# A change to a kernel

A Trainium2 kernel in Tile. Each change is traced through the code before it is run; then its result is given, and at the end why.

## The inputs

The reference program's inputs, by name, type and shape:

~~~text
L0_attn_x: float32 [4, 512, 256]
L0_attn_wq: float32 [2048, 256]
L0_attn_wk: float32 [512, 256]
L0_attn_wv: float32 [512, 256]
L0_attn_wo: float32 [256, 2048]
L0_attn_key_weights: float32 [16]
L0_ffn_router_w: float32 [256, 8]
L0_ffn_router_b: float32 [8]
L0_ffn_expert_w: float32 [8, 256, 256]
L0_ffn_expert_b: float32 [8, 256]
L0_ffn_proj_w: float32 [256, 256]
L0_ffn_proj_b: float32 [256]
L0_ffn_norm_w: float32 [256]
~~~

## The kernel

This version passes the check below.

~~~python
import math
from contextlib import ExitStack
import concourse.bass as bass
import concourse.tile as tile
from concourse import mybir
from concourse.masks import make_causal_mask, make_identity, make_upper_triangular
from concourse._compat import with_exitstack
F32 = mybir.dt.float32
I32 = mybir.dt.int32
AF = mybir.ActivationFunctionType
ALU = mybir.AluOpType
AX = mybir.AxisListType
P = 128
B = 4
S = 512
D = 256
H = 16
KV = 4
G = H // KV
HD = 128
E = 8
NC = D // P
NT = S // P
HALF = HD // 2
BL = 32
NB = P // BL
PARTS = ((0, 1), (2,), (3,))
GB = 2
NK = GB * NT
SLOTS = 2 * NK + E - 1
PAIRS = (SLOTS + 1) // 2
LN_EPS = 1e-5
RMS_EPS = 1e-6
LOWEST = -3.0e38
def macaron_kernel(outer: tile.TileContext, *args):
    outer.close()
    outer.compile()
    with tile.TileContext(outer.nc, schedule_with_timeline_sim=True) as tc:
        macaron(tc, *args)
@with_exitstack
def macaron(ctx: ExitStack, tc: tile.TileContext, x, wq, wk, wv, wo, key_weights, router_w, router_b,
                   expert_w, expert_b, proj_w, proj_b, norm_w, cos, sin, ramp, out):
    nc = tc.nc
    const = ctx.enter_context(tc.tile_pool(name="const", bufs=1))
    work = ctx.enter_context(tc.tile_pool(name="work", bufs=2))
    small = ctx.enter_context(tc.tile_pool(name="small", bufs=3))
    psum = ctx.enter_context(tc.tile_pool(name="psum", bufs=2, space=bass.MemoryType.PSUM))
    dram = ctx.enter_context(tc.tile_pool(name="dram", bufs=1, space=bass.MemoryType.DRAM))
    xs = [const.tile([P, NT, D], F32, tag=f"x{b}", name=f"x{b}") for b in range(B)]
    rw = const.tile([P, NC, E], F32, tag="rw", name="rw")
    rb = const.tile([P, E], F32, tag="rb", name="rb")
    rmp = const.tile([P, E], F32, tag="rmp", name="rmp")
    pw = const.tile([P, NC, D], F32, tag="pw", name="pw")
    pb = const.tile([P, D], F32, tag="pb", name="pb")
    nw = const.tile([P, D], F32, tag="nw", name="nw")
    wq_sb = const.tile([P, NC, H * HD], F32, tag="wq", name="wq_sb")
    wk_sb = const.tile([P, NC, KV * HD], F32, tag="wk", name="wk_sb")
    wv_sb = const.tile([P, NC, KV * HD], F32, tag="wv", name="wv_sb")
    wo_sb = const.tile([P, H, D], F32, tag="wo", name="wo_sb")
    kws = const.tile([P, H], F32, tag="kws", name="kws")
    cos_sb = const.tile([P, S], F32, tag="cos", name="cos_sb")
    sin_sb = const.tile([P, S], F32, tag="sin", name="sin_sb")
    def load_x(b):
        nc.sync.dma_start(xs[b], x[b * S : (b + 1) * S, :].rearrange("(t p) d -> p t d", p=P))
    load_x(0)
    nc.scalar.dma_start(rw, router_w.rearrange("(c p) e -> p c e", p=P))
    nc.scalar.dma_start(rb, router_b.partition_broadcast(P))
    nc.scalar.dma_start(rmp, ramp.partition_broadcast(P))
    places = [
        const.tile([P, NB * sum(t + 1 for t in ts), G * BL], F32, tag=f"turned{i}", name=f"turned{i}")
        for i, ts in enumerate(PARTS)
    ]
    def experts(who, bias_queue):
        room = [places[2][:, :8, :], places[2][:, 8:, :], places[0][:, :8, :], places[1][:, :8, :]]
        ews = [r.rearrange("p (e c h) x -> p e c (h x)", e=2, c=NC) for r in room]
        eb = work.tile([P, E, D], F32, tag="prT", name=f"eb_{who}")
        for j in range(4):
            for c in range(NC):
                e = 2 * j
                nc.sync.dma_start(
                    ews[j][:, :, c, :],
                    expert_w[e : e + 2, c * P : (c + 1) * P, :].rearrange("e p f -> p e f"),
                )
        bias_queue.dma_start(
            eb.rearrange("p e f -> p (e f)"), expert_b.rearrange("e f -> (e f)").partition_broadcast(P)
        )
        return ews, eb
    dense = {0: experts(0, nc.scalar)}
    nc.scalar.dma_start(pw, proj_w.rearrange("(c p) f -> p c f", p=P))
    nc.scalar.dma_start(pb, proj_b.partition_broadcast(P))
    nc.scalar.dma_start(nw, norm_w.partition_broadcast(P))
    for b in range(1, B):
        load_x(b)
    nc.sync.dma_start(wk_sb, wk.rearrange("(c p) n -> p c n", p=P))
    nc.sync.dma_start(wv_sb, wv.rearrange("(c p) n -> p c n", p=P))
    nc.sync.dma_start(cos_sb, cos)
    nc.sync.dma_start(sin_sb, sin)
    nc.sync.dma_start(kws, key_weights.partition_broadcast(P))
    nc.sync.dma_start(wq_sb, wq.rearrange("(c p) n -> p c n", p=P))
    nc.sync.dma_start(wo_sb, wo)
    wb = dram.tile([E, P, NC + 1, D], F32, tag="wb", name="wb")
    for i in range(E // 2):
        nc.sync.dma_start(
            wb[2 * i : 2 * i + 2, :, :NC, :].rearrange("e p c f -> p e (c f)"),
            dense[0][0][i].rearrange("p e c f -> p e (c f)"),
        )
    nc.sync.dma_start(wb[:, :, NC, :].rearrange("e p f -> p e f"), dense[0][1])
    ident = const.tile([P, P], F32, tag="ident", name="ident")
    make_identity(nc, ident)
    mask = const.tile([P, S], F32, tag="mask", name="mask")
    nc.gpsimd.memset(mask[:, : S - BL], 0.0)
    for a in range(NB):
        make_causal_mask(nc, mask[a * BL : (a + 1) * BL, S - BL :], mask_val=LOWEST)
    mhalf = const.tile([P, NT], F32, tag="mhalf", name="mhalf")
    nc.gpsimd.memset(mhalf, -0.5)
    before = const.tile([P, P], F32, tag="before", name="before")
    make_upper_triangular(nc, before, val=1.0, diag=False)
    ones = const.tile([P, P], F32, tag="ones", name="ones")
    nc.gpsimd.memset(ones, 1.0)
    tri = const.tile([P, E, E], F32, tag="tri", name="tri")
    nc.gpsimd.memset(tri, 1.0)
    nc.gpsimd.affine_select(
        out=tri, in_=tri, compare_op=ALU.is_gt, fill=0.0, base=0, pattern=[[1, E], [-1, E]], channel_multiplier=0
    )
    count = const.tile([P, P], F32, tag="count", name="count")
    nc.gpsimd.iota(count, pattern=[[1, P]], base=0, channel_multiplier=0, allow_small_or_imprecise_dtypes=True)
    tens = const.tile([P, NK], F32, tag="tens", name="tens")
    nc.gpsimd.iota(tens, pattern=[[P, NK]], base=0, channel_multiplier=0, allow_small_or_imprecise_dtypes=True)
    token = const.tile([P, NK], F32, tag="token", name="token")
    nc.gpsimd.iota(token, pattern=[[P, NK]], base=0, channel_multiplier=1, allow_small_or_imprecise_dtypes=True)
    nc.gpsimd.tensor_scalar_mul(nw, nw, 0.5)
    nc.gpsimd.tensor_scalar_mul(kws, kws, 1.0 / math.sqrt(HD))
    def layernorm(b, xn, who):
        mv = small.tile([P, NT, 2], F32, tag="mv", name=f"mv_{who}")
        rstd = small.tile([P, NT], F32, tag="rstd", name=f"rstd_{who}")
        for t in range(NT):
            st = small.tile([P, nc.vector.BN_STATS_DIM], F32, tag="st", name=f"st_{who}_{t}")
            nc.vector.bn_stats(st, xs[b][:, t, :])
            nc.vector.bn_aggr(mv[:, t, :], st)
        nc.gpsimd.tensor_scalar_add(rstd, mv[:, :, 1], LN_EPS)
        nc.gpsimd.tensor_tensor(rstd, rstd, mhalf, ALU.pow)
        yield
        for t in range(NT):
            nc.vector.tensor_scalar(
                xn[:, t, :], xs[b][:, t, :], mv[:, t, 0:1], rstd[:, t : t + 1], ALU.subtract, ALU.mult
            )
        yield
    def transposed(xn, xnT, who):
        for c in range(NC):
            pt = psum.tile([P, S], F32, tag="pt", name=f"ptx_{who}_{c}")
            for t in range(NT):
                nc.tensor.transpose(pt[:, t * P : (t + 1) * P], xn[:, t, c * P : (c + 1) * P], ident)
            nc.scalar.copy(xnT[c], pt)
    def ffn_route(f, b, group=None):
        who = f"f{f}_{b}"
        k = NT * (b - group.first) if group else 0
        if group:
            xn = work.tile([P, NT, D], F32, tag="xf", name=f"xn_{who}", bufs=1)
            xnT = [work.tile([P, 2, NC, P], F32, tag="xT", name=f"xnT_{who}_{c}") for c in range(NC)]
            xnT = [a.rearrange("p a c q -> p (a c q)") for a in xnT]
        else:
            both = work.tile([P, 2, NT * D], F32, tag="v", name=f"xn_{who}")
            xn = both[:, 0, :].rearrange("p (t d) -> p t d", d=D)
            xnT = [both[:, 1, c * S : (c + 1) * S] for c in range(NC)]
        yield from layernorm(b, xn, who)
        transposed(xn, xnT, who)
        if group:
            rows = slice(k * P, (k + NT) * P)
            nc.gpsimd.dma_start(group.xn[rows, :].rearrange("(t p) d -> p t d", p=P), xn)
        yield
        pl = psum.tile([P, NT, E], F32, tag="pj", name=f"pl_{who}")
        for t in range(NT):
            for c in range(NC):
                nc.tensor.matmul(
                    pl[:, t, :], xnT[c][:, t * P : (t + 1) * P], rw[:, c, :], start=(c == 0), stop=(c == NC - 1)
                )
        yield
        def st8(n):
            return small.tile([P, NT, E], F32, tag=n, name=f"{n}_{who}", bufs=1)
        def st1(n):
            return small.tile([P, NT], F32, tag=n, name=f"{n}_{who}", bufs=1)
        def wide(a):
            return a.unsqueeze(2).to_broadcast([P, NT, E])
        ramp_b = rmp.unsqueeze(1).to_broadcast([P, NT, E])
        def pick(values, n):
            top, last = st1(f"top{n}"), st1(f"last{n}")
            hit = group.hits[:, n - 1, k : k + NT, :] if group else st8(f"hit{n}")
            nc.vector.tensor_reduce(top, values, AX.X, ALU.max)
            nc.vector.tensor_tensor(hit, values, wide(top), ALU.is_equal)
            nc.vector.tensor_tensor(hit, hit, ramp_b, ALU.mult)
            nc.vector.tensor_reduce(last, hit, AX.X, ALU.max)
            nc.vector.tensor_tensor(hit, hit, wide(last), ALU.is_equal)
            return top, hit
        lg, rest = st8("lg"), st8("rest")
        nc.vector.tensor_tensor(lg, pl, rb.unsqueeze(1).to_broadcast([P, NT, E]), ALU.add)
        top1, hit1 = pick(lg, 1)
        nc.vector.scalar_tensor_tensor(rest, hit1, LOWEST, lg, ALU.mult, ALU.add)
        top2, hit2 = pick(rest, 2)
        e2, w1 = st1("e2"), st1("w1")
        nc.vector.tensor_tensor(e2, top2, top1, ALU.subtract)
        nc.scalar.activation(e2, e2, AF.Exp)
        for t in range(NT):
            nc.gpsimd.tensor_tensor(xn[:, t, :], xn[:, t, :], pb, ALU.add)
        yield
        nc.vector.tensor_scalar_add(w1, e2, 1.0)
        nc.vector.reciprocal(w1, w1)
        if group:
            nc.vector.tensor_scalar_mul(group.w[:, 0, k : k + NT], w1, 0.5)
            nc.vector.tensor_tensor(group.w[:, 1, k : k + NT], e2, group.w[:, 0, k : k + NT], ALU.mult)
            nc.vector.tensor_tensor(group.both[:, k : k + NT, :], hit1, hit2, ALU.add)
            for i in range(k, k + NT):
                nc.gpsimd.tensor_tensor(group.above[:, i + 1, :], group.above[:, i, :], group.both[:, i, :], ALU.add)
            nc.gpsimd.dma_start(group.res[rows, :].rearrange("(t p) d -> p t d", p=P), xn)
            return
        fw = st8("fw")
        nc.vector.tensor_tensor(e2, e2, w1, ALU.mult)
        nc.vector.tensor_tensor(hit1, hit1, wide(w1), ALU.mult)
        nc.vector.tensor_tensor(hit2, hit2, wide(e2), ALU.mult)
        nc.vector.tensor_tensor(fw, hit1, hit2, ALU.add)
        dense_routed[f, b] = xn, xnT, fw
    def ffn_experts(f, b, t, routed, weights):
        _, xnT, fw = routed
        ews, eb = weights
        who = f"f{f}_{b}_{t}"
        acc = work.tile([P, 2, D], F32, tag="ga", name=f"acc_{who}")[:, 0, :]
        for j in range(E // 2):
            ph = psum.tile([P, 2, D], F32, tag="sc", name=f"ph_{who}_{j}", bufs=3)
            for c in range(NC):
                nc.tensor.matmul(
                    ph, xnT[c][:, t * P : (t + 1) * P], ews[j][:, :, c, :],
                    start=(c == 0), stop=(c == NC - 1),
                )
            h = work.tile([P, 2, D], F32, tag="h", name=f"h_{who}_{j}")
            nc.vector.tensor_tensor(h, ph, eb[:, 2 * j : 2 * j + 2, :], ALU.add)
            s = work.tile([P, 2, D], F32, tag="tb", name=f"s_{who}_{j}", bufs=3)
            nc.scalar.activation(s, h, AF.Silu)
            for i in range(2):
                e = 2 * j + i
                if e == 0:
                    nc.vector.tensor_scalar_mul(acc, s[:, i, :], fw[:, t, 0:1])
                else:
                    nc.vector.scalar_tensor_tensor(acc, s[:, i, :], fw[:, t, e : e + 1], acc, ALU.mult, ALU.add)
        return acc
    class Group:
        def __init__(self, f, first):
            self.f, self.first = f, first
            self.xn = dram.tile([NK * P, D], F32, tag=f"xn{f}", name=f"xn_dram{f}")
            self.res = dram.tile([NK * P, D], F32, tag=f"res{f}", name=f"res{f}")
            self.rows = dram.tile([SLOTS * P, D], F32, tag=f"rows{f}", name=f"rows{f}")
            def kept(shape, n, dtype=F32):
                return small.tile(shape, dtype, tag=n, name=f"{n}_{f}", bufs=1)
            self.hits = kept([P, 2, NK, E], "hits")
            self.both = kept([P, NK, E], "both")
            self.above = kept([P, NK + 1, E], "above")
            self.w = kept([P, 2, NK], "w")
            self.slot = kept([P, 2, NK], "slot", I32)
            self.source = kept([P, SLOTS], "source", I32)
            self.expert = kept([1, SLOTS], "expert", I32)
            nc.gpsimd.memset(self.above[:, 0, :], 0.0)
    def ffn_slots(g):
        f = g.f
        def tmp(shape, n, dtype=F32):
            return small.tile(shape, dtype, tag=n, name=f"{n}_{f}", bufs=1)
        def wide(shape, n):
            return work.tile(shape, F32, tag="pr", name=f"{n}_{f}", bufs=5)
        rank = psum.tile([P, NK + 1, E], F32, tag="pj", name=f"rank_{f}")
        nc.tensor.matmul(rank[:, :NK, :], ones, g.above[:, :NK, :], start=True, stop=False)
        nc.tensor.matmul(rank[:, :NK, :], before, g.both, start=False, stop=True)
        nc.tensor.matmul(rank[:, NK, :], ones, g.above[:, NK, :], start=True, stop=True)
        yield
        more = wide([P, E, NK], "more")
        nc.vector.tensor_tensor(
            more, rank[:, NK, :].unsqueeze(2).to_broadcast([P, E, NK]),
            tens.unsqueeze(1).to_broadcast([P, E, NK]), ALU.is_gt,
        )
        tiles, base = tmp([P, E], "tiles"), tmp([P, E], "base")
        nc.vector.tensor_reduce(tiles, more, AX.X, ALU.add)
        sums = wide([P, E, E], "lower")
        nc.vector.tensor_tensor(sums, tiles.unsqueeze(1).to_broadcast([P, E, E]), tri, ALU.mult)
        nc.vector.tensor_reduce(base, sums, AX.X, ALU.add)
        pos = wide([P, NK, E], "pos")
        nc.vector.scalar_tensor_tensor(
            pos, base.unsqueeze(1).to_broadcast([P, NK, E]), float(P), rank[:, :NK, :], ALU.mult, ALU.add
        )
        sel = wide([P, 2, NK, E], "sel")
        for i in range(2):
            nc.vector.tensor_tensor(sel[:, i], g.hits[:, i], pos, ALU.mult)
        slot = tmp([P, 2, NK], "slotf")
        nc.vector.tensor_reduce(slot, sel, AX.X, ALU.add)
        nc.vector.tensor_copy(g.slot, slot)
        yield
        upto = wide([P, SLOTS, E], "upto")[0:1]
        nc.vector.tensor_tensor(
            upto, base[0:1, :].unsqueeze(1).to_broadcast([1, SLOTS, E]),
            count[0:1, :SLOTS].unsqueeze(2).to_broadcast([1, SLOTS, E]), ALU.is_le,
        )
        number = tmp([P, SLOTS], "number")[0:1]
        nc.vector.tensor_reduce(number, upto, AX.X, ALU.add)
        nc.vector.tensor_scalar_add(g.expert, number, -1.0)
        tile_i, place_i = tmp([P, 2, NK], "tilei", I32), tmp([P, 2, NK], "placei", I32)
        nc.vector.tensor_single_scalar(tile_i, g.slot, 7, ALU.logical_shift_right)
        nc.vector.tensor_single_scalar(place_i, g.slot, P - 1, ALU.bitwise_and)
        tile_f, place_f = tmp([P, 2, NK], "tilef"), tmp([P, 2, NK], "placef")
        nc.vector.tensor_copy(tile_f, tile_i)
        nc.vector.tensor_copy(place_f, place_i)
        yield
        source = psum.tile([P, SLOTS], F32, tag="pt", name=f"source_{f}")
        for i in range(2):
            inn = work.tile([P, NK, SLOTS], F32, tag="h", name=f"inn_{f}_{i}")
            nc.vector.tensor_tensor(
                inn, count[:, :SLOTS].unsqueeze(1).to_broadcast([P, NK, SLOTS]),
                tile_f[:, i, :].unsqueeze(2).to_broadcast([P, NK, SLOTS]), ALU.is_equal,
            )
            nc.vector.tensor_tensor(inn, inn, token.unsqueeze(2).to_broadcast([P, NK, SLOTS]), ALU.mult)
            for j in range(GB):
                at = work.tile([P, NT, P], F32, tag="pr", name=f"at_{f}_{i}_{j}", bufs=5)
                nc.vector.tensor_tensor(
                    at, count.unsqueeze(1).to_broadcast([P, NT, P]),
                    place_f[:, i, j * NT : (j + 1) * NT].unsqueeze(2).to_broadcast([P, NT, P]), ALU.is_equal,
                )
                for t in range(NT):
                    k = j * NT + t
                    nc.tensor.matmul(
                        source, at[:, t, :], inn[:, k, :], start=(i == 0 and k == 0), stop=(i == 1 and k == NK - 1)
                    )
                yield
        nc.vector.tensor_copy(g.source, source)
    def slots_pair(g, p):
        n = min(2, SLOTS - 2 * p)
        who = f"{g.f}_{p}"
        wts = []
        xg = work.tile([P, 2, D], F32, tag="xg", name=f"xg_{who}")
        for m in range(n):
            i = 2 * p + m
            e = nc.sync.value_load(g.expert[0:1, i : i + 1], min_val=0, max_val=E - 1)
            wt = work.tile([P, 1, NC + 1, D], F32, tag="wt", name=f"wt_{who}_{m}", bufs=4)
            nc.sync.dma_start(wt, wb[bass.DynSlice(e, 1)].rearrange("e p c f -> p e c f"))
            wts.append(wt)
            nc.gpsimd.indirect_dma_start(
                xg[:, m, :], None, g.xn[:, :], bass.IndirectOffsetOnAxis(ap=g.source[:, i : i + 1], axis=0)
            )
        yield
        yield
        pt = psum.tile([P, 2, NC, P], F32, tag="pt", name=f"ptg_{who}")
        for m in range(n):
            for c in range(NC):
                nc.tensor.transpose(pt[:, m, c, :], xg[:, m, c * P : (c + 1) * P], ident)
        xT = work.tile([P, 2, NC, P], F32, tag="xT", name=f"xT_{who}", bufs=2)
        nc.scalar.copy(xT[:, :n], pt[:, :n])
        yield
        ph = psum.tile([P, 2, D], F32, tag="pt", name=f"phg_{who}")
        h = work.tile([P, 2, D], F32, tag="h", name=f"hg_{who}")
        for m in range(n):
            for c in range(NC):
                nc.tensor.matmul(ph[:, m, :], xT[:, m, c, :], wts[m][:, 0, c, :], start=(c == 0), stop=(c == NC - 1))
        for m in range(n):
            nc.vector.tensor_tensor(h[:, m, :], ph[:, m, :], wts[m][:, 0, NC, :], ALU.add)
        s = work.tile([P, 2, D], F32, tag="tb", name=f"sg_{who}", bufs=3)
        nc.scalar.activation(s[:, :n], h[:, :n], AF.Tanh, scale=0.5)
        yield
        nc.vector.scalar_tensor_tensor(h[:, :n], s[:, :n], 1.0, h[:, :n], ALU.add, ALU.mult)
        yield
        nc.sync.dma_start(g.rows[2 * p * P : (2 * p + n) * P, :].rearrange("(m p) d -> p m d", p=P), h[:, :n])
    def combine(g, k):
        who = f"{g.f}_{k}"
        ga = work.tile([P, 2, D], F32, tag="ga", name=f"ga_{who}")
        for i in range(2):
            nc.gpsimd.indirect_dma_start(
                ga[:, i, :], None, g.rows[:, :], bass.IndirectOffsetOnAxis(ap=g.slot[:, i, k : k + 1], axis=0)
            )
        yield
        yield
        yield
        acc = ga[:, 0, :]
        nc.vector.tensor_scalar_mul(acc, acc, g.w[:, 0, k : k + 1])
        nc.vector.scalar_tensor_tensor(acc, ga[:, 1, :], g.w[:, 1, k : k + 1], acc, ALU.mult, ALU.add)
        res = work.tile([P, D], F32, tag="res", name=f"res_{who}")
        nc.gpsimd.dma_start(res, g.res[k * P : (k + 1) * P, :])
        yield
        yield from ffn_finish(g.f, g.first + k // NT, k % NT, res, acc)
    def ffn_finish(f, b, t, y, acc):
        who = f"f{f}_{b}_{t}"
        pt = psum.tile([P, NC, P], F32, tag="pt", name=f"ptc_{who}")
        for c in range(NC):
            nc.tensor.transpose(pt[:, c, :], acc[:, c * P : (c + 1) * P], ident)
        accT = work.tile([P, NC, P], F32, tag="accT", name=f"accT_{who}", bufs=1)
        nc.scalar.copy(accT, pt)
        yield
        po = psum.tile([P, D], F32, tag="pj", name=f"po_{who}")
        for c in range(NC):
            nc.tensor.matmul(po, accT[:, c, :], pw[:, c, :], start=(c == 0), stop=(c == NC - 1))
        nc.vector.tensor_tensor(y, po, y, ALU.add)
        yield
        sq = work.tile([P, 2 * D], F32, tag="h", name=f"sq_{who}")[:, :D]
        ms = small.tile([P, 1], F32, tag="ms", name=f"ms_{who}")
        nc.scalar.activation(sq, y, AF.Square, accum_out=ms)
        nc.gpsimd.tensor_scalar(ms, ms, 1.0 / D, RMS_EPS, ALU.mult, ALU.add)
        nc.gpsimd.tensor_tensor(ms, ms, mhalf[:, 0:1], ALU.pow)
        yield
        nc.vector.scalar_tensor_tensor(y, y, ms, nw, ALU.mult, ALU.mult)
        nc.gpsimd.tensor_tensor(xs[b][:, t, :], xs[b][:, t, :], y, ALU.add)
        if f == 1:
            r = b * S + t * P
            queue = nc.gpsimd if b < GB else nc.sync
            queue.dma_start(out[r : r + P, :], xs[b][:, t, :])
    def rope(dst, ps, who, scale=None):
        def blocks(a):
            return a.rearrange("p (k q) -> p k q", q=BL)
        tb = work.tile([P, S], F32, tag="tb", name=f"tb_{who}", bufs=3)
        lo, hi = slice(0, HALF), slice(HALF, HD)
        for o, i in ((lo, hi), (hi, lo)):
            if scale is None:
                nc.scalar.copy(tb[o, :], ps[i, :])
            else:
                nc.scalar.mul(tb[o, :], ps[i, :], scale[i, :])
        if scale is None:
            nc.vector.tensor_tensor(dst, blocks(ps), blocks(cos_sb), ALU.mult)
        else:
            nc.vector.scalar_tensor_tensor(dst, blocks(ps), scale, blocks(cos_sb), ALU.mult, ALU.mult)
        nc.vector.tensor_tensor(tb, tb, sin_sb, ALU.mult)
        nc.gpsimd.tensor_tensor(dst, dst, blocks(tb), ALU.subtract)
    def attn_prepare(b):
        who = f"a{b}"
        xn = work.tile([P, NT, D], F32, tag="xf", name=f"xn_{who}", bufs=1)
        yield from layernorm(b, xn, who)
        xnT = work.tile([P, NC, S], F32, tag="xnT", name=f"xnT_{who}")
        transposed(xn, [xnT[:, c, :] for c in range(NC)], who)
        yield
        v = work.tile([P, NT, KV * HD], F32, tag="v", name=f"v_{who}")
        for t in range(NT):
            pv = psum.tile([P, KV * HD], F32, tag="pj", name=f"pv_{who}_{t}")
            for c in range(NC):
                nc.tensor.matmul(
                    pv, xnT[:, c, t * P : (t + 1) * P], wv_sb[:, c, :], start=(c == 0), stop=(c == NC - 1)
                )
            nc.scalar.copy(v[:, t, :], pv)
            if t == 1:
                yield
        prep[b] = xnT, v
    def projected(xnT, w, h, who):
        ps = psum.tile([P, S], F32, tag="pj", name=f"pp_{who}")
        for c in range(NC):
            nc.tensor.matmul(
                ps, w[:, c, h * HD : (h + 1) * HD], xnT[:, c, :], start=(c == 0), stop=(c == NC - 1)
            )
        return ps
    def attn_k(b, kv, prep):
        kT = work.tile([P, S], F32, tag="kT", name=f"kT_{b}_{kv}")
        rope(kT.rearrange("p (k q) -> p k q", q=BL), projected(prep[0], wk_sb, kv, f"k_{b}_{kv}"), f"k_{b}_{kv}")
        return kT
    def attn_q(b, h, prep, qT):
        rope(qT[:, :, h % G, :], projected(prep[0], wq_sb, h, f"q_{b}_{h}"), f"q_{b}_{h}", kws[:, h : h + 1])
    def attn_scores(ts, part, qT, kT, who):
        turned = places[part]
        runs = NB * sum(t + 1 for t in ts)
        first = 0
        for t in ts:
            nm = small.tile([P, NB], F32, tag="nm", name=f"nm_{who}_{t}")
            sums = small.tile([P, NB], F32, tag="sums", name=f"sums_{who}_{t}")
            prs = []
            for r in range(NB):
                n = (NB * t + r + 1) * BL
                ps = psum.tile([P, S], F32, tag="sc", name=f"ps_{who}_{t}_{r}", bufs=3)
                nc.tensor.matmul(ps[:, :n], qT[:, NB * t + r, :, :], kT[:, :n], start=True, stop=True)
                nc.vector.tensor_tensor_reduce(
                    out=ps[:, :n], in0=ps[:, :n], in1=mask[:, S - n :], scale=-1.0, scalar=-LOWEST,
                    op0=ALU.add, op1=ALU.min, accum_out=nm[:, r : r + 1],
                )
                pr = work.tile([P, S], F32, tag="pr", name=f"pr_{who}_{t}_{r}", bufs=5)
                nc.scalar.activation(
                    pr[:, :n], ps[:, :n], AF.Exp, bias=nm[:, r : r + 1], scale=-1.0, accum_out=sums[:, r : r + 1]
                )
                prs.append((n, pr))
            nc.vector.reciprocal(sums, sums)
            for r, (n, pr) in enumerate(prs):
                nc.scalar.mul(pr[:, :n], pr[:, :n], sums[:, r : r + 1])
                nc.vector.transpose(
                    turned[:, first : first + n // BL, r * BL : (r + 1) * BL],
                    pr[:, :n].rearrange("p (k i) -> p k i", i=BL),
                )
            first += NB * (t + 1)
        prT = work.tile([P, NB, NT * G * BL], F32, tag="prT", name=f"prT_{who}")
        for g in range(NB):
            for c in range(NB):
                nc.sync.dma_start(
                    prT[c * BL : (c + 1) * BL, g, : runs * BL].rearrange("p (j x) -> p j x", x=G * BL),
                    turned[g * BL : (g + 1) * BL, c:runs:NB, :],
                )
        return prT
    def attn_values(b, kv, ts, prT, v):
        oTs = []
        first = 0
        for t in ts:
            who = f"{b}_{kv}_{t}"
            po = psum.tile([P, G, P], F32, tag="po", name=f"pa_{who}", bufs=1)
            for j in range(t + 1):
                nc.tensor.matmul(
                    po, v[:, j, kv * HD : (kv + 1) * HD], prT[:, :, (first + j) * P : (first + j + 1) * P],
                    start=(j == 0), stop=(j == t),
                )
            first += t + 1
            oT = work.tile([P, G, P], F32, tag="oT", name=f"oT_{who}")
            nc.scalar.copy(oT, po)
            oTs.append((b, kv, t, oT))
        return oTs
    def attn_out(b, kv, t, oT):
        pw_ = psum.tile([P, D], F32, tag="pt", name=f"pw_{b}_{kv}_{t}")
        for i in range(G):
            nc.tensor.matmul(
                pw_, oT[:, i, :], wo_sb[:, kv * G + i, :], start=(i == 0), stop=(i == G - 1)
            )
        nc.vector.tensor_tensor(xs[b][:, t, :], pw_, xs[b][:, t, :], ALU.add)
    def at_once(steps):
        for _ in steps:
            pass
    def ffn_dense(f, b, weights, ahead=None):
        routed = dense_routed.pop((f, b))
        late = None
        for t in range(NT):
            acc = ffn_experts(f, b, t, routed, weights)
            if late is not None:
                at_once(ffn_finish(f, b, t - 1, routed[0][:, t - 1, :], late))
            late = acc
            if t == 1 and ahead is not None:
                at_once(ahead)
        at_once(ffn_finish(f, b, NT - 1, routed[0][:, NT - 1, :], late))
    NU = KV * len(PARTS)
    groups = [(b, kv) for b in range(B) for kv in range(KV)]
    units = [(g, ts) for g in range(len(groups)) for ts in PARTS]
    prep, kTs, qTs = {}, {}, {}
    def project(g, heads):
        if g >= len(groups):
            return
        b, kv = groups[g]
        for i in heads:
            if i == 0:
                kTs[g] = attn_k(b, kv, prep[b])
                qTs[g] = work.tile([P, S // BL, G, BL], F32, tag="qT", name=f"qT_{b}_{kv}")
            attn_q(b, kv * G + i, prep[b], qTs[g])
    prTs = {}
    def score(n):
        if n < len(units):
            g, ts = units[n]
            who = "_".join(str(i) for i in (*groups[g], ts[0]))
            prTs[n] = attn_scores(ts, PARTS.index(ts), qTs[g], kTs[g], who)
    dense_routed = {}
    at_once(ffn_route(0, 0))
    ffn_dense(0, 0, dense[0], ffn_route(0, 1))
    ffn_dense(0, 1, dense[0], attn_prepare(0))
    for turned, ts in zip(places, PARTS):
        first = 0
        for t in ts:
            for c in range(1, NB):
                nc.gpsimd.memset(turned[:, first + NB * t + c, : c * BL], 0.0)
            first += NB * (t + 1)
    project(0, range(G))
    score(0)
    project(1, (0, 1))
    score(1)
    PLACES = 4
    begin = {}
    def at(place, steps):
        begin.setdefault(place, []).append(steps)
    def routed_ffn(f, first, routes, slots):
        def route(b):
            if f not in gs:
                gs[f] = Group(f, first)
            yield from ffn_route(f, b, gs[f])
        def later(steps, *args):
            yield from steps(gs[f], *args)
        for b, place in zip((first, first + 1), routes):
            at(place, route(b))
        at(slots, later(ffn_slots))
        place = slots + 8
        for p in range(PAIRS):
            at(place + 2 * p, later(slots_pair, p))
        place += 2 * PAIRS + 5
        for k in range(NK):
            at(place + 3 * k, later(combine, k))
    gs = {}
    L = PLACES * NU
    routed_ffn(0, 2, (0, 4), 10)
    routed_ffn(1, 0, (L + 20, 2 * L + 6), 2 * L + 14)
    for b in range(1, B):
        at(b * L - 28, attn_prepare(b))
    at(3 * L + 32, ffn_route(1, 2))
    running = []
    def place(i):
        running.extend(begin.get(i, ()))
        for steps in list(running):
            if next(steps, "done") == "done":
                running.remove(steps)
    waiting = []
    for n, (g, ts) in enumerate(units):
        b, kv = groups[g]
        place(PLACES * n)
        part = PARTS.index(ts)
        project(g + (1 if part == 0 else 2), ((2, 3), (0,), (1,))[part])
        place(PLACES * n + 1)
        score(n + 2)
        place(PLACES * n + 2)
        for w in waiting:
            attn_out(*w)
        place(PLACES * n + 3)
        waiting = attn_values(b, kv, ts, prTs.pop(n), prep[b][1])
    dense[1] = experts(1, nc.sync)
    for w in waiting:
        attn_out(*w)
    ffn_dense(1, B - 2, dense[1], ffn_route(1, B - 1))
    ffn_dense(1, B - 1, dense[1])
def kernel(**inputs):
    import numpy as np
    import concourse.bacc as bacc
    from concourse.bass_utils import run_bass_kernel_spmd
    def given(name):
        return np.asarray(inputs["L0_" + name])
    def rows(a):
        return np.ascontiguousarray(a.T)
    inv_freq = np.float32(1.0) / np.power(np.float32(10000.0), np.arange(HALF, dtype=np.float32) / np.float32(HALF))
    ang = inv_freq[:, None] * np.arange(S, dtype=np.float32)[None, :]
    cos, sin = np.cos(ang), np.sin(ang)
    arrays = {
        "x": np.ascontiguousarray(given("attn_x").reshape(B * S, D)),
        "wq": rows(given("attn_wq")),
        "wk": rows(given("attn_wk")),
        "wv": rows(given("attn_wv")),
        "wo": np.ascontiguousarray(given("attn_wo").T.reshape(H, HD, D).transpose(1, 0, 2)),
        "key_weights": given("attn_key_weights"),
        "router_w": given("ffn_router_w"),
        "router_b": given("ffn_router_b"),
        "expert_w": given("ffn_expert_w"),
        "expert_b": given("ffn_expert_b"),
        "proj_w": given("ffn_proj_w"),
        "proj_b": given("ffn_proj_b"),
        "norm_w": given("ffn_norm_w"),
        "cos": np.concatenate([cos, cos]).astype(np.float32),
        "sin": np.concatenate([sin, -sin]).astype(np.float32),
        "ramp": np.arange(E, 0, -1).astype(np.float32),
    }
    nc = bacc.Bacc("TRN2", target_bir_lowering=False, num_devices=1)
    args = [
        nc.dram_tensor(f"in_{name}_dram", a.shape, mybir.dt.from_np(a.dtype), kind="ExternalInput").ap()
        for name, a in arrays.items()
    ]
    out = nc.dram_tensor("out_0_dram", (B * S, D), F32, kind="ExternalOutput").ap()
    with tile.TileContext(nc) as tc:
        macaron_kernel(tc, *args, out)
    r = run_bass_kernel_spmd(nc, [{f"in_{name}_dram": a for name, a in arrays.items()}], core_ids=[0])
    return r.results[0]["out_0_dram"].reshape(B, S, D)
~~~

## The check

Each version is built for the chip and then run in the instruction-level simulator with its race detector on. The run must end, and the outputs must be finite and agree with the reference within bounds. A version can fail by a data race, a semaphore race, a deadlock, NaN or inf, wrong values, a read of memory that it has not written, or a refusal by the build. The simulator fills memory that was never written with NaN and refuses most reads of bytes that still belong to an earlier tile. Tile gives a tile its slot at its first write; tiles of one tag take their slots in the order in which the code first writes them, while other ready work may be reordered; a deadlock over slots is found when the kernel is built.

## Change 1, to the kernel above

~~~diff
--- before.py
+++ after.py
@@ -25,10 +25,8 @@
 BL = 32
 NB = P // BL
 PARTS = ((0, 1), (2,), (3,))
-GB = 2
-NK = GB * NT
-SLOTS = 2 * NK + E - 1
-PAIRS = (SLOTS + 1) // 2
+MAXB = 3
+MAXK = MAXB * NT
 LN_EPS = 1e-5
 RMS_EPS = 1e-6
 LOWEST = -3.0e38
@@ -124,10 +122,10 @@
     )
     count = const.tile([P, P], F32, tag="count", name="count")
     nc.gpsimd.iota(count, pattern=[[1, P]], base=0, channel_multiplier=0, allow_small_or_imprecise_dtypes=True)
-    tens = const.tile([P, NK], F32, tag="tens", name="tens")
-    nc.gpsimd.iota(tens, pattern=[[P, NK]], base=0, channel_multiplier=0, allow_small_or_imprecise_dtypes=True)
-    token = const.tile([P, NK], F32, tag="token", name="token")
-    nc.gpsimd.iota(token, pattern=[[P, NK]], base=0, channel_multiplier=1, allow_small_or_imprecise_dtypes=True)
+    tens = const.tile([P, MAXK], F32, tag="tens", name="tens")
+    nc.gpsimd.iota(tens, pattern=[[P, MAXK]], base=0, channel_multiplier=0, allow_small_or_imprecise_dtypes=True)
+    token = const.tile([P, MAXK], F32, tag="token", name="token")
+    nc.gpsimd.iota(token, pattern=[[P, MAXK]], base=0, channel_multiplier=1, allow_small_or_imprecise_dtypes=True)
     nc.gpsimd.tensor_scalar_mul(nw, nw, 0.5)
     nc.gpsimd.tensor_scalar_mul(kws, kws, 1.0 / math.sqrt(HD))
     def layernorm(b, xn, who):
@@ -222,7 +220,8 @@
         _, xnT, fw = routed
         ews, eb = weights
         who = f"f{f}_{b}_{t}"
-        acc = work.tile([P, 2, D], F32, tag="ga", name=f"acc_{who}")[:, 0, :]
+        ga = work.tile([P, 2, D], F32, tag="ga", name=f"acc_{who}")
+        acc = ga[:, 0, :]
         for j in range(E // 2):
             ph = psum.tile([P, 2, D], F32, tag="sc", name=f"ph_{who}_{j}", bufs=3)
             for c in range(NC):
@@ -240,25 +239,32 @@
                     nc.vector.tensor_scalar_mul(acc, s[:, i, :], fw[:, t, 0:1])
                 else:
                     nc.vector.scalar_tensor_tensor(acc, s[:, i, :], fw[:, t, e : e + 1], acc, ALU.mult, ALU.add)
-        return acc
+        return ga
     class Group:
-        def __init__(self, f, first):
-            self.f, self.first = f, first
-            self.xn = dram.tile([NK * P, D], F32, tag=f"xn{f}", name=f"xn_dram{f}")
-            self.res = dram.tile([NK * P, D], F32, tag=f"res{f}", name=f"res{f}")
-            self.rows = dram.tile([SLOTS * P, D], F32, tag=f"rows{f}", name=f"rows{f}")
-            def kept(shape, n, dtype=F32):
-                return small.tile(shape, dtype, tag=n, name=f"{n}_{f}", bufs=1)
-            self.hits = kept([P, 2, NK, E], "hits")
-            self.both = kept([P, NK, E], "both")
-            self.above = kept([P, NK + 1, E], "above")
-            self.w = kept([P, 2, NK], "w")
-            self.slot = kept([P, 2, NK], "slot", I32)
-            self.source = kept([P, SLOTS], "source", I32)
-            self.expert = kept([1, SLOTS], "expert", I32)
+        def __init__(self, f, first, nb):
+            self.f, self.first, self.nb = f, first, nb
+            self.who = f"{f}_{first}"
+            self.nk = nk = nb * NT
+            self.slots = slots = 2 * nk + E - 1
+            self.pairs = (slots + 1) // 2
+            self.xn = dram.tile([nk * P, D], F32, tag=f"xn{self.who}", name=f"xn_dram{self.who}")
+            self.res = dram.tile([nk * P, D], F32, tag=f"res{self.who}", name=f"res{self.who}")
+            self.rows = dram.tile([slots * P, D], F32, tag=f"rows{self.who}", name=f"rows{self.who}")
+            own, room = ("_one", NT) if nb == 1 else ("", MAXK)
+            def kept(shape, n, used, dtype=F32):
+                a = small.tile(shape, dtype, tag=n + own, name=f"{n}_{self.who}", bufs=1)
+                return a[used]
+            al = slice(None)
+            self.hits = kept([P, 2, room, E], "hits", (al, al, slice(nk)))
+            self.both = kept([P, room, E], "both", (al, slice(nk)))
+            self.above = kept([P, room + 1, E], "above", (al, slice(nk + 1)))
+            self.w = kept([P, 2, room], "w", (al, al, slice(nk)))
+            self.slot = kept([P, 2, room], "slot", (al, al, slice(nk)), I32)
+            self.source = kept([P, 2 * room + E - 1], "source", (al, slice(slots)), I32)
+            self.expert = kept([1, 2 * room + E - 1], "expert", (al, slice(slots)), I32)
             nc.gpsimd.memset(self.above[:, 0, :], 0.0)
     def ffn_slots(g):
-        f = g.f
+        f, NK, SLOTS = g.who, g.nk, g.slots
         def tmp(shape, n, dtype=F32):
             return small.tile(shape, dtype, tag=n, name=f"{n}_{f}", bufs=1)
         def wide(shape, n):
@@ -271,7 +277,7 @@
         more = wide([P, E, NK], "more")
         nc.vector.tensor_tensor(
             more, rank[:, NK, :].unsqueeze(2).to_broadcast([P, E, NK]),
-            tens.unsqueeze(1).to_broadcast([P, E, NK]), ALU.is_gt,
+            tens[:, :NK].unsqueeze(1).to_broadcast([P, E, NK]), ALU.is_gt,
         )
         tiles, base = tmp([P, E], "tiles"), tmp([P, E], "base")
         nc.vector.tensor_reduce(tiles, more, AX.X, ALU.add)
@@ -285,7 +291,7 @@
         sel = wide([P, 2, NK, E], "sel")
         for i in range(2):
             nc.vector.tensor_tensor(sel[:, i], g.hits[:, i], pos, ALU.mult)
-        slot = tmp([P, 2, NK], "slotf")
+        slot = tmp([P, 2, MAXK], "slotf")[:, :, :NK]
         nc.vector.tensor_reduce(slot, sel, AX.X, ALU.add)
         nc.vector.tensor_copy(g.slot, slot)
         yield
@@ -294,13 +300,13 @@
             upto, base[0:1, :].unsqueeze(1).to_broadcast([1, SLOTS, E]),
             count[0:1, :SLOTS].unsqueeze(2).to_broadcast([1, SLOTS, E]), ALU.is_le,
         )
-        number = tmp([P, SLOTS], "number")[0:1]
+        number = tmp([P, 2 * MAXK + E - 1], "number")[0:1, :SLOTS]
         nc.vector.tensor_reduce(number, upto, AX.X, ALU.add)
         nc.vector.tensor_scalar_add(g.expert, number, -1.0)
-        tile_i, place_i = tmp([P, 2, NK], "tilei", I32), tmp([P, 2, NK], "placei", I32)
+        tile_i, place_i = (tmp([P, 2, MAXK], n, I32)[:, :, :NK] for n in ("tilei", "placei"))
         nc.vector.tensor_single_scalar(tile_i, g.slot, 7, ALU.logical_shift_right)
         nc.vector.tensor_single_scalar(place_i, g.slot, P - 1, ALU.bitwise_and)
-        tile_f, place_f = tmp([P, 2, NK], "tilef"), tmp([P, 2, NK], "placef")
+        tile_f, place_f = (tmp([P, 2, MAXK], n)[:, :, :NK] for n in ("tilef", "placef"))
         nc.vector.tensor_copy(tile_f, tile_i)
         nc.vector.tensor_copy(place_f, place_i)
         yield
@@ -311,8 +317,8 @@
                 inn, count[:, :SLOTS].unsqueeze(1).to_broadcast([P, NK, SLOTS]),
                 tile_f[:, i, :].unsqueeze(2).to_broadcast([P, NK, SLOTS]), ALU.is_equal,
             )
-            nc.vector.tensor_tensor(inn, inn, token.unsqueeze(2).to_broadcast([P, NK, SLOTS]), ALU.mult)
-            for j in range(GB):
+            nc.vector.tensor_tensor(inn, inn, token[:, :NK].unsqueeze(2).to_broadcast([P, NK, SLOTS]), ALU.mult)
+            for j in range(g.nb):
                 at = work.tile([P, NT, P], F32, tag="pr", name=f"at_{f}_{i}_{j}", bufs=5)
                 nc.vector.tensor_tensor(
                     at, count.unsqueeze(1).to_broadcast([P, NT, P]),
@@ -326,8 +332,8 @@
                 yield
         nc.vector.tensor_copy(g.source, source)
     def slots_pair(g, p):
-        n = min(2, SLOTS - 2 * p)
-        who = f"{g.f}_{p}"
+        n = min(2, g.slots - 2 * p)
+        who = f"{g.who}_{p}"
         wts = []
         xg = work.tile([P, 2, D], F32, tag="xg", name=f"xg_{who}")
         for m in range(n):
@@ -362,7 +368,7 @@
         yield
         nc.sync.dma_start(g.rows[2 * p * P : (2 * p + n) * P, :].rearrange("(m p) d -> p m d", p=P), h[:, :n])
     def combine(g, k):
-        who = f"{g.f}_{k}"
+        who = f"{g.who}_{k}"
         ga = work.tile([P, 2, D], F32, tag="ga", name=f"ga_{who}")
         for i in range(2):
             nc.gpsimd.indirect_dma_start(
@@ -377,13 +383,13 @@
         res = work.tile([P, D], F32, tag="res", name=f"res_{who}")
         nc.gpsimd.dma_start(res, g.res[k * P : (k + 1) * P, :])
         yield
-        yield from ffn_finish(g.f, g.first + k // NT, k % NT, res, acc)
-    def ffn_finish(f, b, t, y, acc):
+        yield from ffn_finish(g.f, g.first + k // NT, k % NT, res, ga)
+    def ffn_finish(f, b, t, y, ga):
         who = f"f{f}_{b}_{t}"
         pt = psum.tile([P, NC, P], F32, tag="pt", name=f"ptc_{who}")
         for c in range(NC):
-            nc.tensor.transpose(pt[:, c, :], acc[:, c * P : (c + 1) * P], ident)
-        accT = work.tile([P, NC, P], F32, tag="accT", name=f"accT_{who}", bufs=1)
+            nc.tensor.transpose(pt[:, c, :], ga[:, 0, c * P : (c + 1) * P], ident)
+        accT = ga[:, 1, :].rearrange("p (c q) -> p c q", c=NC)
         nc.scalar.copy(accT, pt)
         yield
         po = psum.tile([P, D], F32, tag="pj", name=f"po_{who}")
@@ -401,7 +407,7 @@
         nc.gpsimd.tensor_tensor(xs[b][:, t, :], xs[b][:, t, :], y, ALU.add)
         if f == 1:
             r = b * S + t * P
-            queue = nc.gpsimd if b < GB else nc.sync
+            queue = nc.gpsimd if b < B - 1 else nc.sync
             queue.dma_start(out[r : r + P, :], xs[b][:, t, :])
     def rope(dst, ps, who, scale=None):
         def blocks(a):
@@ -513,16 +519,15 @@
     def at_once(steps):
         for _ in steps:
             pass
-    def ffn_dense(f, b, weights, ahead=None):
+    def ffn_dense(f, b, weights, between):
         routed = dense_routed.pop((f, b))
         late = None
         for t in range(NT):
-            acc = ffn_experts(f, b, t, routed, weights)
+            ga = ffn_experts(f, b, t, routed, weights)
             if late is not None:
                 at_once(ffn_finish(f, b, t - 1, routed[0][:, t - 1, :], late))
-            late = acc
-            if t == 1 and ahead is not None:
-                at_once(ahead)
+            late = ga
+            between(t)
         at_once(ffn_finish(f, b, NT - 1, routed[0][:, NT - 1, :], late))
     NU = KV * len(PARTS)
     groups = [(b, kv) for b in range(B) for kv in range(KV)]
@@ -543,53 +548,78 @@
             g, ts = units[n]
             who = "_".join(str(i) for i in (*groups[g], ts[0]))
             prTs[n] = attn_scores(ts, PARTS.index(ts), qTs[g], kTs[g], who)
+    PLACES = 4
+    L = PLACES * NU
+    begin, running, done = {}, [], set()
+    def at(place, steps):
+        begin.setdefault(place, []).append(steps)
+    def place(i):
+        running.extend(begin.pop(i, ()))
+        for steps in list(running):
+            if next(steps, "done") == "done":
+                running.remove(steps)
+    def until(needed, steps, *args):
+        while not done.issuperset(needed):
+            yield
+        yield from steps(*args)
+    def marked(name, steps, *args):
+        yield from steps(*args)
+        done.add(name)
+    def routed_rows(g, apart, apart2):
+        for p in range(g.pairs):
+            running.append(marked(("pair", g.who, p), slots_pair, g, p))
+            for _ in range(apart):
+                yield
+        while not done.issuperset(("pair", g.who, p) for p in range(g.pairs)):
+            yield
+        for k in range(g.nk):
+            running.append(marked(("tile", g.f, g.first + k // NT, k % NT), combine, g, k))
+            for _ in range(apart2):
+                yield
+    def routed_ffn(f, first, routes, slots, apart, apart2):
+        group = []
+        nb = len(routes)
+        def route(b):
+            if not group:
+                group.append(Group(f, first, nb))
+            yield from ffn_route(f, b, group[0])
+        def of(steps, *args):
+            yield from steps(group[0], *args)
+        bs = range(first, first + nb)
+        for b, p in zip(bs, routes):
+            at(p, until([("attention", b)] if f else [], marked, ("route", f, b), route, b))
+        at(slots, until([("route", f, b) for b in bs], marked, ("slots", f, first), of, ffn_slots))
+        at(slots, until([("slots", f, first)], of, routed_rows, apart, apart2))
+    def rows_of(b):
+        return [("tile", 0, b, t) for t in range(NT)]
     dense_routed = {}
     at_once(ffn_route(0, 0))
-    ffn_dense(0, 0, dense[0], ffn_route(0, 1))
-    ffn_dense(0, 1, dense[0], attn_prepare(0))
+    one = Group(0, 1, 1)
+    ffn_dense(0, 0, dense[0], lambda t: at_once(ffn_route(0, 1, one)) if t == 1 else None)
+    at_once(attn_prepare(0))
     for turned, ts in zip(places, PARTS):
         first = 0
         for t in ts:
             for c in range(1, NB):
                 nc.gpsimd.memset(turned[:, first + NB * t + c, : c * BL], 0.0)
             first += NB * (t + 1)
+    at(-6, routed_rows(one, 1, 1))
+    at_once(ffn_slots(one))
     project(0, range(G))
+    place(-6)
     score(0)
-    project(1, (0, 1))
+    place(-5)
+    project(1, (0,))
+    place(-4)
+    project(1, (1,))
+    place(-3)
     score(1)
-    PLACES = 4
-    begin = {}
-    def at(place, steps):
-        begin.setdefault(place, []).append(steps)
-    def routed_ffn(f, first, routes, slots):
-        def route(b):
-            if f not in gs:
-                gs[f] = Group(f, first)
-            yield from ffn_route(f, b, gs[f])
-        def later(steps, *args):
-            yield from steps(gs[f], *args)
-        for b, place in zip((first, first + 1), routes):
-            at(place, route(b))
-        at(slots, later(ffn_slots))
-        place = slots + 8
-        for p in range(PAIRS):
-            at(place + 2 * p, later(slots_pair, p))
-        place += 2 * PAIRS + 5
-        for k in range(NK):
-            at(place + 3 * k, later(combine, k))
-    gs = {}
-    L = PLACES * NU
-    routed_ffn(0, 2, (0, 4), 10)
-    routed_ffn(1, 0, (L + 20, 2 * L + 6), 2 * L + 14)
+    place(-2)
+    place(-1)
+    routed_ffn(0, 2, (8, 12), 18, 2, 2)
+    routed_ffn(1, 0, (L + 32, 2 * L + 6, 3 * L + 6), 3 * L + 8, 1, 1)
     for b in range(1, B):
-        at(b * L - 28, attn_prepare(b))
-    at(3 * L + 32, ffn_route(1, 2))
-    running = []
-    def place(i):
-        running.extend(begin.get(i, ()))
-        for steps in list(running):
-            if next(steps, "done") == "done":
-                running.remove(steps)
+        at(b * L - 28, until(rows_of(b), attn_prepare, b))
     waiting = []
     for n, (g, ts) in enumerate(units):
         b, kv = groups[g]
@@ -601,13 +631,19 @@
         place(PLACES * n + 2)
         for w in waiting:
             attn_out(*w)
+        if n % NU == 0:
+            done.add(("attention", b - 1))
         place(PLACES * n + 3)
         waiting = attn_values(b, kv, ts, prTs.pop(n), prep[b][1])
     dense[1] = experts(1, nc.sync)
     for w in waiting:
         attn_out(*w)
-    ffn_dense(1, B - 2, dense[1], ffn_route(1, B - 1))
-    ffn_dense(1, B - 1, dense[1])
+    at_once(ffn_route(1, B - 1))
+    ffn_dense(1, B - 1, dense[1], lambda t: [place(B * L + 4 * t + i) for i in range(4)])
+    i = B * L + 4 * NT
+    while running:
+        place(i)
+        i += 1
 def kernel(**inputs):
     import numpy as np
     import concourse.bacc as bacc
~~~

### Trace

1. The diff, hunk by hunk.
   - Constants: `GB`, `NK`, `SLOTS` and `PAIRS` go; `MAXB = 3` and `MAXK = 12` come.
   - `tens` and `token` grow to 12 columns.
   - `ffn_experts` returns the whole `ga` tile.
   - `Group` takes `nb` and has `_one` tags when `nb == 1`.
   - `ffn_slots` slices its temporaries from `MAXK` sizes.
   - `slots_pair` takes its size from `g`, and it and `combine` take their names from `g.who`.
   - `ffn_finish` puts `accT` in `ga[:, 1, :]`; tag `accT` goes.
   - `out` queue choice and the `ffn_dense` callback change.
   - A new scheduler appears: `until`, `marked`, `routed_rows`. Batch 1 of f=0 is routed and f=1 routes three batches.
   - The tail runs `place` between dense tiles, then drains `running`.

2. Shapes. nb=1 gives nk=4, 15 slots, 8 pairs; nb=2 gives 8, 23, 12; nb=3 gives 12, 31, 16. With nk=12, `inn` is 12*31*4 = 1488 B and `upto` is 31*8*4 = 992 B, both inside 2048 B slots. `rank` takes 13*8*4 = 416 B of its bank. An expert has at most nk*128 rows, and `tens[:, :NK]` counts up to nk tiles, so the slot bound 2nk+7 holds.

3. SBUF, in bytes, small tiles padded to 32.
   - const: `xs` 16384, router 128, `pw`/`pb`/`nw` 4096, wq 16384, wk+wv 8192, wo 16384, `kws` 64, cos+sin 4096, places 6144+6144+8192 = 20480, the rest 4512. Total 90720.
   - work: prT 16384, xf 4096, xT 4096, v 16384, ga 4096, h 4096, tb 6144, pr 10240, xg 4096, wt 12288, res 2048, xnT 8192, kT 4096, qT 16384, oT 4096. Total 116736.
   - small: triple-buffered 576, st8 640, st1 192, tmp 672, kept 2016, `_one` 736. Total 4832.
   - Sum 212288. The Trainium skill's SBUF page gives about 208 KiB usable, about 212,800. It fits by about 500 bytes, and would not with the old 1024-byte `accT`. PSUM stays pt 2, pj 2, sc 3, po 1 = 8 banks.

4. Does `accT` in `ga[:, 1, :]` destroy an operand? In `combine` that half is last read by `scalar_tensor_tensor(acc, ga[:, 1, :], ...)`, before the copy. In dense use the half is unwritten, and `nc.scalar.copy(accT, pt)` writes all 256 columns before the matmul reads them. The same tile carries both, so the dependency is tracked. Closed.

5. Is `prep[1]` ready? `routed_rows(one, 1, 1)` starts at -6. Pair p is first stepped at -5+p; `slots_pair` has 5 yields, so pair 7 runs places 2 to 7. The row generator precedes it in `running`, so it sees the mark at 8. Combine k begins at 9+k and takes 8 steps; k=3 ends at 19. `attn_prepare(1)` begins at 20 and ends at 24. `project(g + 2, (0,))` first needs batch 1 at n=7, place 28. Met.

6. Is `prep[2]` ready? Routes run 8–13 and 12–17. Slots run 18–25 (7 yields). Pair p is appended at 25+2p, so pair 11 runs 48–53. Combine k is appended at 54+2k and ends at 62+2k; k=3 ends at 68, ahead of `attn_prepare(2)` in the place-68 list. Preparation ends at 72, and is needed at n=19, place 76. For batch 3, tile k=7 ends at 76, and preparation starts at 116. No missing key.

7. Tag reuse of `hits`, `w`, `slot`, bufs=1. `Group(1, 0, 3)` is made at place 80. Group (0,2) reads `w` last at combine 7's fourth step, place 72. No old reader is coded after the new write. The `_one` tags serve one group only. Tag `xf`: route 2 finishes at 13 before route 3 writes at 13, being earlier in the list. Closed.

8. f=1 timing. Attention marks 0, 1, 2 are added at n=12, 24, 36, after places 50, 98, 146; routes start at 80, 102, 150. Each reads `xs` after the last `attn_out`. Slots run 155–164 (9 yields), pairs are appended 164–179, the last ends at 185, combines first step at 187–198 and end by 205. Dense calls place 192–207 and the while loop drains any rest. Every row of `out` is written.

9. Could pairs one place apart deadlock on `wt`, bufs=4? Pair p+2 asks for its `wt` in the place where pair p takes step 3; pair p reads its weights at step 4. The release needs `ph` (pt), `h` and `xT`. None of those queues has an earlier-coded tile depending on pair p+2, whose own such tiles come later. The wait resolves.

10. Combines one place apart ask for `ga` beyond its 2 slots. Combine k+2 waits for combine k's `po` matmul, coded 3 places later. That needs a pt and a pj slot, whose earlier tiles depend on older combines only. `res` k+2 waits for `res` k, released by a step coded before `po` k+2. No cycle inside combines.

11. The tail is riskier: `ga_t` of a dense tile waits for combines whose `sq` (tag `h`) is coded after the dense `h` tiles. Take t=1, coded after place 195. The order is dense `ga_0`, combines 192–195, `ga_1`. `ga_1` needs combine 194 released, so `po` 194, so `po` 192 released, so `res` 192, so `res` 190 released, so `sq` 190, coded at 196 behind `h_0..h_3`. While `ga_1` is blocked, `s_0`, `s_1`, `s_2` take the three tb slots, so `h_2` is freed; only `h_3` is stuck waiting for `s_3`. One `h` slot remains, and each `sq` passes through it. Dense finish(0) needs only `ga_0`. The chain advances and `ga_1` gets its slot. For t=0, `po` 190 needs only `res` 188, which has a free slot.

12. Forecast. Numbers, names and indices hold, and cross-engine reads pass through tracked tiles. The riskiest access is the dense `ga` first write among crowded combines; `work.tile([P, 2, D], F32, tag="tb", ..., bufs=3)` closes it by leaving one `h` slot moving. The margin of about 500 bytes is the remaining doubt. A pass is expected.

Verdict before the run: it passes the check (chance of passing: 80 in 100).

### Result

The version passed the check.

## Why change 1 passed

A near version deadlocked:

~~~text
DeadlockException: Deadlock detected!
Tile above_1_0_4274 (needed by I-4279, InstMemset from kernel.py::265) is waiting for a slot of tag 'above' of pool 'small' (bufs=1); all of that tag's slots are held by above_0_2_1457.
Tile w_0_1_282 (needed by I-449, InstTensorScalarPtr from kernel.py::206) is waiting for a slot of tag 'w1' of pool 'small' (bufs=1); all of that tag's slots are held by w1_f0_1_440.
Tile res_0_1_2_1753 (needed by I-1754, InstDMACopy from kernel.py::384) is waiting for a slot of tag 'res' of pool 'work' (bufs=2); all of that tag's slots are held by res_0_1_0_1627, res_0_1_1_1689.
[cut]
~~~

From that version to this one:

~~~diff
--- before.py
+++ after.py
@@ -251,5 +251,5 @@
             self.res = dram.tile([nk * P, D], F32, tag=f"res{self.who}", name=f"res{self.who}")
             self.rows = dram.tile([slots * P, D], F32, tag=f"rows{self.who}", name=f"rows{self.who}")
-            own, room = ("1", NT) if nb == 1 else ("", MAXK)
+            own, room = ("_one", NT) if nb == 1 else ("", MAXK)
             def kept(shape, n, used, dtype=F32):
                 a = small.tile(shape, dtype, tag=n + own, name=f"{n}_{self.who}", bufs=1)
~~~

The easiest break is the tag name of the one-batch group. `ffn_route` already uses `st1("w1")`, a one-slot tag of pool `small`. `Group` builds its tags as `n + own`, and the passing version has `own, room = ("_one", NT)`, so the group's weights take tag `w_one`, apart from `w1`.

The near version had `"1"`, so `"w" + "1"` gave `w1`. Route (0, 1) writes its temporary with `tensor_scalar_add(w1, e2, 1.0)`, then runs `tensor_scalar_mul(group.w[:, 0, k : k + NT], w1, 0.5)`. That instruction is the first write of the group's tile and also reads the tile that holds the only slot. The message shows exactly this: `w_0_1_282`, needed by I-449, waits for tag 'w1', held by `w1_f0_1_440`. I-449 would have to finish before its own slot could come free.

The rule comes from the check's text and the message: a slot is given at first write, and one tag shares its `bufs` slots. The waits on `above` and `res` likely follow from the stalled group, whose weights every `combine` of batch 1 needs. Of the seven `_one` names, only `w` met an existing tag once "1" was added.

On a chip. No chip run of this version is shown, and a pass in the simulator leaves that open.

The trace in hindsight. The forecast was right, but no step compared the group's new tags with tags already in pool `small`. Step 7 came nearest with "The `_one` tags serve one group only", which is true but asks only about other groups; step 12's "names ... hold" rested on no such comparison. The recounts agree: 212288 bytes and about 500 spare, batch 1's last combine at place 19, batch 2's preparation at 68 to 72, and f=1 combines ending by 205. The build's acceptance settles step 3's space doubt and step 11's doubt over `ga` in the tail.

To carry over. When a change builds pool tags by joining a name and a suffix, write out each resulting tag and compare it with every tag of that pool, above all with `bufs=1` tags whose tile is read by the instruction that first writes the new one.
